# A change to a kernel

A Trainium2 kernel in raw Bass. Each change is traced through the code before it is run; then its result is given, and at the end why.

## The inputs

From the reference program:

~~~python
kernel_name = 'mk_seq_postln_d1_jaxref_r4_96e495'
~~~

The reference program's inputs, by name, type and shape:

~~~text
L0_attn_hidden_states: float32 [8, 512, 256]
L0_attn_w_qkv: float32 [1024, 256]
L0_attn_w_gated: float32 [512, 256]
L0_attn_w_proj: float32 [256, 512]
L0_attn_decay: float32 [8]
L0_ffn_gate_w: float32 [8, 256]
L0_ffn_fc1_w: float32 [8, 1024, 256]
L0_ffn_fc1_b: float32 [8, 1, 1024]
L0_ffn_fc2_w: float32 [8, 1024, 256]
L0_ffn_fc2_b: float32 [8, 1, 256]
~~~

## The kernel

This version passes the check below. Parts that the changes do not touch are left out, as marked.

~~~python
from contextlib import ExitStack
import numpy as np
import concourse.bass as bass
from concourse import mybir
from concourse.alu_op_type import AluOpType as ALU
F32 = mybir.dt.float32
F32R = mybir.dt.float32r
BF16 = mybir.dt.bfloat16
I32 = mybir.dt.int32
U32 = mybir.dt.uint32
ACT = mybir.ActivationFunctionType
AX = mybir.AxisListType.X
P = 128
B, T, D = 8, 512, 256
NH, DK, DV = 8, 32, 64
VD = NH * DV
NC = T // P
N = B * T
TILES = N // P
KD = D // P
E, H, TOPK = 8, 1024, 2
CAP = TOPK * N // E
SLOTS = E * CAP
HB = H // P
UT = 512
UM = UT // P
UNITS = SLOTS // UT
# ... lines 28 to 30 left out
def need(eng, sem, value):
    if not isinstance(value, int) or value > 0:
        eng.wait_ge(sem, value)
def hold(eng, sem, value, held):
    if not isinstance(value, int) or value > 0:
        eng.wait_ge(sem, value)
        eng.sem_inc(held, 1)
class Chunk:
    def __init__(self, b, c, lag=0):
        self.c = (c - lag) % NC
        self.b = b + (c - lag) // NC
        self.n = self.b * NC + self.c
        self.live = not isinstance(self.n, int) or 0 <= self.n < TILES
        self.par = self.c % 2
    def uses(self):
        return self.b * (NC // 2) + self.c // 2
# ... lines 47 to 60 left out
def moe_layer(nc, xT, xk, wT, wpT, decay, gwT, w1T, b1, w2, b2, rope, consts, out):
    with ExitStack() as top:
        def dram(name, shape, dt=F32):
            return nc.dram_tensor(name, shape, dt, kind="Internal").ap()
        def sem(name):
            return top.enter_context(nc.semaphore(name))
        def sb(name, shape, dt=F32, ctx=top):
            return ctx.enter_context(nc.sbuf_tensor(name, shape, dt))
# ... lines 69 to 94 left out
        gather_first = [sem(f"gather_first{m}") for m in range(UM)]
# ... lines 96 to 99 left out
        act_held, dve_held, pool_held = (sem(f"{x}_held") for x in ("act", "dve", "pool"))
# ... lines 101 to 116 left out
        def sources(dve, table, table_spread, marks):
            def chain(instruction):
                in_turn(dve, instruction)
# ... lines 120 to 124 left out
            both = [ids_t[:, o, :, :].rearrange("p j c -> p (j c)") for o in range(2)]
# ... lines 126 to 140 left out
        one = attention(nc, sem, locals())
# ... lines 142 to 163 left out
def attention(nc, sem, v):
    xT, xk, wT, wpT, decay, gwT = (v[k] for k in ("xT", "xk", "wT", "wpT", "decay", "gwT"))
# ... lines 166 to 169 left out
    before = const[:, 128:256]
    with ExitStack() as ctx:
        def sb(name, shape, dt=F32):
            return ctx.enter_context(nc.sbuf_tensor(name, shape, dt))
# ... lines 174 to 177 left out
        wp_hi, wp_lo = (sb(f"wp_{x}", [P, VD // P, D + E], F32R) for x in ("hi", "lo"))
        w_raw = raw[:, 0:KD * W3].rearrange("p (k n) -> p k n", k=KD)
        wp_raw = raw[:, KD * W3:KD * W3 + VD * 2].rearrange("p (k n) -> p k n", n=D)
        gw = sb("gw", [P, KD, E])
        gw_mid = sb("gw_mid", [P, KD, E])
# ... lines 183 to 200 left out
        low_i = sb("low_i", [P, NC, TOPK], I32)
# ... lines 202 to 208 stand in the diff
        qk = sb("qk", [P, 2, 2 * D])
# ... lines 210 to 223 left out
        gt_hi, gt_lo = (sb(f"gt_{x}", [P, VD // P, P], F32R) for x in ("hi", "lo"))
# ... lines 225 to 231 left out
        best = sb("best", [P, 8])
        besti = sb("besti", [P, 8], U32)
# ... lines 234 to 238 left out
        slot = sb("slot", [P, NC, 2], I32)
        ps_qk = psum("ps_qk", [P, 512])
# ... lines 241 to 245 left out
        ps_y = psum("ps_y", [P, 512])
        at_mark = [rot_a[:, :], rot_b[:, :], qk[:, 0, :], qk[:, 1, :]]
        mark_low = [m[:, 0:2 * P].rearrange("p (j t) -> p j t", j=TOPK) for m in at_mark]
        mark_id, mark_spread = ([m[:, a:a + P].rearrange("p (j t) -> p j t", j=TOPK) for m in at_mark]
# ... lines 250 to 256 stand in the diff
        xhi_done v_out gate_done t_out square_done ghi_done gate_act
        xlo_done rotated qfade_done probs_done state_done ssum_done normed_done gated_done glo_done z_done
        zstat_done zmean_done x1_done best_done gate_dve besti_done hot_done slot_step count_done
        spread_set qk_sum kfade_done svar_done srstd_done zvar_done zrstd_done zshift_done state_c_done
        slot_done token_set""".split()
        s = {k: sem(k) for k in names}
        ids_sent, x1_saved, acc_saved = v["ids_sent"], v["x1_saved"], v["acc_saved"]
        w_in = [sem(f"w_in{j}") for j in range(4)]
        w_hi_done, w_lo_dve, w_lo_pool = sem("w_hi_done"), sem("w_lo_dve"), sem("w_lo_pool")
        nth_high = (1, 3, 2, 4)
        low_part = ((w_lo_dve, 1), (w_lo_dve, 2), (w_lo_pool, 1), (w_lo_pool, 2))
# ... lines 268 to 274 stand in the diff
        wp_rows = probs[:, 1, :, :].rearrange("p h t -> p (h t)").rearrange("p (k n) -> p k n", k=KD)
        def sync(sp):
            def load_columns(m):
                need(sp, s["xlo_done"], m.n - NC + 1)
                sp.dma_start(xt_raw[:, m.c], xT[:, :, bass.ds(m.n * P, P)]).then_inc(xt_in[m.c], 16)
# ... lines 280 to 287 stand in the diff
            sp.dma_start(dpow[:, 0:1], decay).then_inc(s["decay_in"], 16)
            load_columns(Chunk(0, 0))
# ... lines 290 to 292 left out
            sp.dma_start(gw[:, :, :], gwT).then_inc(s["gw_in"], 16)
# ... lines 294 to 300 left out
            sp.dma_start(probs[:, 0], bass.AP(rows, 257, [[1, P], [512, NH], [1, P]])).then_inc(s["fades_in"], 16)
            for j in range(4):
                sp.dma_start(fade_q[DK * j:DK * j + DK, :, :],
                             bass.AP(rows, 512 * j + 128, [[0, DK], [2048, 2], [1, P]])).then_inc(s["fades_in"], 16)
# ... lines 305 to 311 left out
            for j in range(TOPK):
                half = slot_ids[j * SLOTS:(j + 1) * SLOTS, :].rearrange("(p c) o -> p (c o)", p=P)
                sp.dma_start(half, blank[:, 0:SLOTS * 2 // P]).then_inc(s["ids_set"], 16)
            def step(b, c):
# ... lines 316 to 318 left out
                m = Chunk(b, c, 3)
                if m.live:
                    sp.wait_ge(s["x1_done"], m.n + 1)
                    sp.dma_start(x1_rows[bass.ds(m.n * P, P), :], x1[:, m.par, :]).then_inc(x1_saved[m.par], 16)
                    sp.dma_start(acc_rows[bass.ds(m.n * P, P), :], x1[:, m.par, :]).then_inc(acc_saved[m.par], 16)
# ... lines 324 to 333 stand in the diff
                            sp.wait_ge(*low_part[j])
# ... lines 335 to 337 left out
                    else:
                        half = slice(HB // 2 * (c - KD), HB // 2 * (c - KD + 1))
                        sp.dma_start(v["w2_raw"][:, half, :], v["w2"][0][:, half, :]).then_inc(v["expert_in"], 16)
# ... lines 341 to 355 left out
            steps(sp, step, end)
# ... lines 357 to 363 stand in the diff
                raw, high, _ = parts[j]
                act.activation(high, raw, ACT.Copy).then_inc(w_hi_done, 1)
            def proj_out(k):
                act.wait_ge(s["gate_pe"], k + 2)
                act.activation(wp_rows[:, k, :], ps_y[:, :], ACT.Copy).then_inc(s["gate_act"], 1)
            split_x(Chunk(0, 0))
# ... lines 370 to 375 left out
            def step(b, c):
# ... lines 377 to 382 left out
                if m.live:
                    act.wait_ge(s["g_done"], m.n + 1)
# ... lines 385 to 433 left out
            def end():
# ... lines 435 to 437 left out
                act.wait_ge(s["ids_turned"], 1)
# ... lines 439 to 442 left out
        def tensor(pe):
# ... lines 444 to 447 left out
            def three(out_, a_hi, a_lo, b_hi, b_lo, last, first=True):
                pe.matmul(out_, a_hi, b_hi, start=first, stop=False, skip_group_check=True)
                pe.matmul(out_, a_hi, b_lo, start=False, stop=False, skip_group_check=True)
                return pe.matmul(out_, a_lo, b_hi, start=False, stop=last, skip_group_check=True)
# ... lines 452 to 461 left out
            def product(m1):
# ... lines 463 to 470 left out
                if m1.c > 0:
                    pe.wait_ge(s["qfade_done"], m1.b * (NC - 1) + m1.c)
                    pe.wait_ge(s["state_done"], m1.b * (NC - 1) + m1.c)
                    for g in range(2):
                        o = pe.matmul(ps_o[:, 256 * g:256 * g + 256], q_fade[:, m1.par, g, :], state[:, m1.par, g, :],
                                      start=False, stop=g == 1, skip_group_check=True)
                o.then_inc(s["o_done"], 1)
            def counts(m3):
                pe.matmul(ps_qk[:, 0:16], before_b[:, :], hot[:, m3.par, :], start=True, stop=True)
                pe.matmul(ps_qk[:, 16:32], ones_b[:, :], hot[:, m3.par, :], start=True, stop=True).then_inc(s["c_done"], 1)
# ... lines 481 to 499 stand in the diff
                o.then_inc(s["n_done"], 1)
            def fill(out_, marks, k):
                for j in range(TOPK):
                    c = slice(SLOTS // P * j, SLOTS // P * j + SLOTS // P)
                    o = pe.matmul(out_[:, c], mark_low[k][:, j, :], marks[k][:, j, :], start=k == 0 and j == 0,
                                  stop=k == NC - 1 and j == TOPK - 1, skip_group_check=True)
                return o
            def step(b, c):
                m0, m1, m2, m3 = (Chunk(b, c, lag) for lag in range(4))
                if m0.live:
                    if isinstance(m0.n, int) and m0.n == 1:
# ... lines 511 to 517 stand in the diff
                if m1.live:
                    product(m1)
                if m0.live:
# ... lines 521 to 523 left out
                    project(ps_g, m0, 2 * D + VD).then_inc(s["g_done"], 1)
# ... lines 525 to 541 left out
                    o.then_inc(s["t_done"], 1)
                if m3.live:
# ... lines 544 to 549 stand in the diff
                    pe.wait_ge(s["gate_act"], 2)
                    for i in range(VD // P):
                        for k in range(KD):
                            o = pe.matmul(ps_y[:, E * i:E * i + E], wp_rows[:, k, P * i:P * i + P], gw_mid[:, k, :],
# ... lines 554 to 567 left out
                if m0.live:
# ... lines 569 to 571 left out
                    for g in range(2):
                        for j in range(4):
                            r = slice(DK * j, DK * j + DK)
                            o = pe.matmul(ps_s[:, j, P * g:P * g + P], qk_t[r, m0.par, 2 + g, :], qk_t[r, m0.par, g, :],
# ... lines 576 to 582 stand in the diff
                    pe.wait_ge(s["t_out"], m0.n + 1)
                    turn_gated(m1)
            def busy(times):
                for _ in range(times):
                    pe.matmul(ps_mix[:, 512:1024], w_hi[:, 0, 0:P], w_hi[:, 0, 0:512], start=True, stop=True)
            def end():
                a, b, c = (Chunk(B - 1, c) for c in range(1, NC))
                pe.wait_ge(s["rotated"], 2 * TILES)
                pe.wait_ge(s["count_done"], a.n)
                pe.matmul(ps_iota, ones_b[:, :], before_b[:, :], start=True, stop=True).then_inc(s["iota_out"], 1)
                product(c)
                pe.wait_ge(s["hot_done"], a.n + 1)
                counts(a)
                out_proj(b)
                busy(12)
# ... lines 598 to 601 left out
                pe.wait_ge(s["iota_set"], 2)
# ... lines 603 to 609 left out
                t.then_inc(s["ids_turned"], 1)
                pe.wait_ge(s["mark_pool"], 1)
                fill(table, mark_id, 0).then_inc(v["table_done"], 1)
# ... lines 613 to 615 left out
                for k in range(1, NC - 1):
                    pe.wait_ge(s["mark_pool"], k + 1)
                    fill(table, mark_id, k).then_inc(v["table_done"], 1)
# ... lines 619 to 629 stand in the diff
        def vector(dve):
            def split_x(m):
                dve.wait_ge(s["xhi_done"], m.n + 1)
                dve.tensor_tensor(xt_lo[:, m.c], xt_raw[:, m.c], xt_hi[:, m.c].bitcast(F32), ALU.subtract)\
                   .then_inc(s["xlo_done"], 1)
            def chain(instruction):
                v["in_turn"](dve, instruction)
# ... lines 637 to 649 left out
            def split_weights(j):
                raw, high, low = parts[j]
                dve.wait_ge(w_hi_done, nth_high[j])
                dve.tensor_tensor(low, raw, high.bitcast(F32), ALU.subtract).then_inc(w_lo_dve, 1)
# ... lines 654 to 677 left out
            def rotate(m, first):
# ... lines 679 to 682 left out
                dve.tensor_tensor(rot_a[:, :], ps_qk[:, :], cos_t[:, m.c, :], ALU.mult).then_inc(s["rotated"], 1)
                pairs = [t.rearrange("p (f two) -> p f two", two=2)
                         for t in (rot_b[:, :], ps_qk[:, :], sin_t[:, m.c, :])]
                dve.tensor_tensor(pairs[0], pairs[1][:, :, ::-1], pairs[2], ALU.mult).then_inc(s["rotated"], 1)
            def setup(n):
                if n == 0:
                    split_x(Chunk(0, 1))
                    dve.wait_ge(s["fades_in"], 16 * 5)
# ... lines 691 to 698 stand in the diff
                if n == 2:
                    dve.wait_ge(s["gate_act"], 3)
                    dve.tensor_tensor(wp_lo[:, :, D:D + E], ps_y[:, 0:4 * E].rearrange("p (k e) -> p k e", e=E),
                                      wp_hi[:, :, D:D + E].bitcast(F32), ALU.subtract).then_inc(s["gate_dve"], 1)
# ... lines 703 to 707 left out
            def norm(m):
                dve.wait_ge(s["srstd_done"], m.n + 1)
                need(dve, s["gated_done"], m.n)
                dve.tensor_tensor(normed[:, :].rearrange("p (h c) -> p h c", h=NH),
                                  ps_o[:, :].rearrange("p (h c) -> p h c", h=NH),
                                  srstd[:, m.par, :].unsqueeze(2).to_broadcast([P, NH, DV]), ALU.mult)\
                   .then_inc(s["normed_done"], 1)
                dve.wait_ge(s["normed_done"], m.n + 1)
                dve.wait_ge(s["gate_done"], m.n + 1)
# ... lines 717 to 722 stand in the diff
                dve.tensor_tensor(place[:, :], ps_qk[:, 0:16], count[:, :], ALU.add).then_inc(s["slot_step"], 1)
                dve.wait_ge(s["slot_step"], 5 * m.n + 1)
                dve.tensor_tensor(count[:, :], ps_qk[:, 16:32], count[:, :], ALU.add).then_inc(s["count_done"], 1)
            def total(m):
# ... lines 727 to 732 stand in the diff
                dve.wait_ge(s["z_done"], m.n + 1)
                dve.bn_stats(zstat[:, m.par, :], z[:, m.par, :]).then_inc(s["zstat_done"], 1)
            def moments(m):
                hold(dve, s["zstat_done"], m.n + 1, v["dve_held"])
# ... lines 737 to 747 left out
            def new_state(m):
# ... lines 749 to 754 left out
                else:
                    for g in range(2):
                        o = dve.scalar_tensor_tensor(new[:, g, :], old[:, g, :], fade_c[:, g:g + 1], part[:, g, :],
# ... lines 758 to 767 stand in the diff
                dve.tensor_tensor(hot[:, m.par, :].rearrange("p (j e) -> p j e", e=E), iota8,
                                  besti[:, 0:2].unsqueeze(2).to_broadcast([P, 2, E]), ALU.is_equal)\
# ... lines 770 to 796 left out
            def step(b, c):
                m0, m1, m2, m3, m4 = (Chunk(b, c, lag) for lag in range(5))
# ... lines 799 to 810 left out
                if m4.live:
                    slots(m4)
                if m3.live:
                    shift(m3)
# ... lines 815 to 826 stand in the diff
                    v["low_weights"](dve, (2 * c, 2 * c + 1) if c < NC - 1 else ())
            def cut(m):
                dve.wait_ge(s["slot_done"], m.n + 1)
                chain(dve.tensor_scalar(low_i[:, m.c, :], slot[:, m.c, :], P - 1, None, ALU.bitwise_and))
                dve.tensor_copy(low_f[:, m.c, :], low_i[:, m.c, :])
                dve.tensor_tensor(high_f[:, m.c, :], slot[:, m.c, :], low_i[:, m.c, :], ALU.subtract)\
                   .then_inc(s["cut_done"], 1)
            def mark_spread_of(m):
                dve.wait_ge(s["spread_set"], m.n + 1)
                dve.wait_ge(s["cut_done"], m.c + 1)
                for j in range(TOPK):
                    c = slice(SLOTS // P * j, SLOTS // P * j + SLOTS // P)
                    o = dve.tensor_scalar(mark_spread[m.c][:, j, :], iota_high[:, c], high_f[:, m.c, j:j + 1],
                                          token[:, m.c, j, 1:2], ALU.is_equal, ALU.mult)
                o.then_inc(s["mark_dve"], 1)
            def end():
# ... lines 843 to 852 left out
                dve.wait_ge(s["iota_out"], 1)
                dve.tensor_copy(iota[:, :], ps_iota).then_inc(s["iota_set"], 1)
                dve.tensor_scalar(iota_high[:, :], ps_iota, float(P), None, ALU.mult).then_inc(s["iota_set"], 1)
# ... lines 856 to 878 left out
                dve.wait_ge(s["last_id_set"], 1)
                dve.wait_ge(s["cut_done"], NC)
                dve.wait_ge(s["iota_set"], 2)
# ... lines 882 to 887 left out
                o.then_inc(s["mark_dve"], 1)
# ... lines 889 to 894 stand in the diff
            steps(dve, step, end)
        def gpsimd(pool):
# ... lines 897 to 905 left out
            pool.tensor_scalar(last_id[:, :, :], token0, -float(N), None, ALU.add).then_inc(s["last_id_set"], 1)
            def split_weights(j):
                raw, high, low = parts[j]
                pool.wait_ge(w_hi_done, nth_high[j])
                pool.tensor_tensor(low, raw, high.bitcast(F32), ALU.subtract).then_inc(w_lo_pool, 1)
# ... lines 911 to 915 left out
            def rotated_sum(m):
                need(pool, s["t_done"], m.n - 1)
                pool.wait_ge(s["rotated"], 2 * m.n + 2)
                pool.tensor_tensor(qk[:, m.par, :], rot_a[:, :], rot_b[:, :], ALU.add).then_inc(s["qk_sum"], 1)
# ... lines 920 to 927 left out
            def norm_root(m):
                hold(pool, s["ssum_done"], m.n + 1, v["pool_held"])
                pool.tensor_scalar(svar[:, :], ssum[:, m.par, :], EPS, None, ALU.add).then_inc(s["svar_done"], 1)
# ... lines 931 to 943 left out
            def row_root(m):
                hold(pool, s["zmean_done"], m.n + 1, v["pool_held"])
                pool.tensor_scalar(zvar[:, :], zmean[:, m.par, 1:2], EPS, None, ALU.add).then_inc(s["zvar_done"], 1)
                need(pool, s["x1_done"], m.n - 1)
                pool.wait_ge(s["zvar_done"], m.n + 1)
                pool.tensor_tensor(zrstd[:, m.par, :], zvar[:, :], half_neg[:, 0:1], ALU.pow)\
                    .then_inc(s["zrstd_done"], 1)
# ... lines 951 to 960 left out
            def step(b, c):
                m0, m1, m2, m3 = (Chunk(b, c, lag) for lag in range(4))
# ... lines 963 to 982 left out
            def mark(m):
# ... lines 984 to 989 left out
                o.then_inc(s["mark_pool"], 1)
            def mark_spread_of(m):
                hold(pool, s["spread_set"], m.n + 1, v["pool_held"])
                for j in range(TOPK):
                    col = slice(SLOTS // P * j, SLOTS // P * j + SLOTS // P)
                    o = pool.tensor_scalar(mark_spread[m.c][:, j, :], iota_high[:, col], high_f[:, m.c, j:j + 1],
                                           token[:, m.c, j, 1:2], ALU.is_equal, ALU.mult)
                o.then_inc(s["mark_pool"], 1)
            def end():
                first, a, b, c = (Chunk(B - 1, c) for c in range(NC))
                norm_root(c)
                row_root(b)
                pool.wait_ge(s["t_done"], TILES)
                pool.wait_ge(s["last_id_set"], 1)
# ... lines 1004 to 1013 stand in the diff
    w1T, w2, out = (v[k] for k in ("w1T", "w2", "out"))
# ... lines 1015 to 1021 left out
    UE = UNITS // E
# ... lines 1023 to 1025 left out
    EARLY = UNITS - UE
    GROUP = 4
    GROUPS = TILES // GROUP
    STAT_SLOT = 5
    APPLY_SLOT = 8
    with ExitStack() as ctx:
        def sb(name, shape, dt=F32):
            return ctx.enter_context(nc.sbuf_tensor(name, shape, dt))
# ... lines 1034 to 1066 left out
        turned xhi xlo fc1_done relu_done hhi_done hlo_done fc2_half fc2_done
        picked_in picked_out rows_scaled half_set
        fstat_done fmean_done fstep frstd_done fshift_done fin_done fin_last gen_saved
        late_scaled late_sum lstat_done lmean_done lstep lrstd_done lshift_done late_done late_saved""".split()
        s = {k: sem(k + "_2") for k in names}
# ... lines 1072 to 1078 stand in the diff
                unit(0, q, False)
            with eng.Fori(1, E // 2 - 1) as i:
# ... lines 1081 to 1083 left out
                unit(E // 2 - 1, q, True)
        def early_added(eng):
# ... lines 1086 to 1091 stand in the diff
                sp.dma_start(w2_raw, w2[bass.ds(e, 1)].rearrange("a p k n -> (a p) k n")).then_inc(expert_in, 16)
            early_added(sp)
# ... lines 1094 to 1100 stand in the diff
                sp.dma_start(out[g * span:(g + 1) * span, :].rearrange("(p a) d -> p a d", p=P), acc_all[:, g])\
                    .then_inc(s["gen_saved"], 16)
            sp.wait_ge(s["gen_saved"], 16 * GROUPS)
            sp.wait_ge(s["late_saved"], 16 * UE * UM)
        def scalar(act):
# ... lines 1106 to 1116 left out
            def relu(e, u, k):
# ... lines 1118 to 1121 left out
                if late:
                    act.wait_ge(s["fc2_done"], g - 2)
# ... lines 1124 to 1141 left out
            def scale(u, par, nth):
                if isinstance(u, int) and u == 0:
                    act.wait_ge(s["tables_set"], 4)
                for m in range(UM):
                    if m % 2 == 0:
                        act.wait_ge(rows_done[par], 2 * nth + m // 2 + 1)
                    act.activation(rows_out[:, par, m, :], rows_out[:, par, m, :], ACT.Copy,
                                   scale=share[:, bass.ds(u * UM + m, 1)]).then_inc(s["rows_scaled"], 1)
# ... lines 1150 to 1154 left out
            def unit(i, q, last):
                u, e = i * PAIR + q, i * 2 + q // UE
                for k in range(2, HB + 2):
# ... lines 1158 to 1165 left out
                    if last and q >= UE:
                        slot = (q - UE) * HB + k - 2
# ... lines 1168 to 1176 left out
        def tensor(pe):
            def three(out_, a_hi, a_lo, b_hi, b_lo, last, first):
                pe.matmul(out_, a_hi, b_hi, start=first, stop=False, skip_group_check=True)
                pe.matmul(out_, a_hi, b_lo, start=False, stop=False, skip_group_check=True)
                return pe.matmul(out_, a_lo, b_hi, start=False, stop=last, skip_group_check=True)
# ... lines 1182 to 1189 left out
            def fc1(e, u, par, ue, k):
                g = u * HB + k
                if k == 0 and ue == 0:
                    pe.wait_ge(v["wlo_done"], (e + 1) * HB)
# ... lines 1194 to 1201 left out
            def fc2(e, u, par, ue, k, before):
# ... lines 1203 to 1212 left out
                o.then_inc(s["fc2_done"], 1)
            pe.wait_ge(v["ids_out"], 1)
            def turn_half(h):
                for m in (2 * h, 2 * h + 1):
                    pe.wait_ge(v["gather_first"][m], 16)
# ... lines 1218 to 1221 left out
            def fc1_half(h):
                pe.wait_ge(s["xlo"], h + 1)
                t = slice(HALF * h, HALF * h + HALF)
                for k in range(2):
                    c = slice(P * k, P * k + P)
                    for d in range(KD):
                        o = three(ps_h[k][:, t], w1_hi[0][:, d, c], w1_lo[0][:, d, c], xg_hi[:, 0, d, t], xg_lo[:, 0, d, t],
                                  h == 1 and d == KD - 1, h == 0 and d == 0)
                    if h == 1:
                        o.then_inc(s["fc1_done"], 1)
# ... lines 1232 to 1240 stand in the diff
            fc1_half(1)
            def unit(i, q, last):
                u = i * PAIR + q
                for k in range(2, HB + 2):
                    if k < HB:
# ... lines 1246 to 1252 left out
        def vector(dve):
            def weights(e, par, piece):
                dve.wait_ge(v["whi_done"], e * HB + piece + 1)
                c = slice(P * piece, P * piece + P)
                dve.tensor_tensor(w1_lo[par][:, :, c], w1_raw[:, :, c], w1_hi[par][:, :, c].bitcast(F32), ALU.subtract)
                dve.tensor_tensor(w2_lo[par][:, piece, :], w2_raw[:, piece, :], w2_hi[par][:, piece, :].bitcast(F32),
                                  ALU.subtract).then_inc(v["wlo_done"], 1)
            def turned(u, par):
                for k in range(KD):
                    dve.wait_ge(s["xhi"], KD * u + k + 1)
                    dve.tensor_tensor(xg_lo[:, par, k, :], ps_x[:, UT * k:UT * k + UT], xg_hi[:, par, k, :].bitcast(F32),
                                      ALU.subtract).then_inc(s["xlo"], 1)
# ... lines 1265 to 1273 left out
            def chain(instruction):
                v["in_turn"](dve, instruction)
            dve.wait_ge(v["ids_added"], 2)
            for h in range(2):
                t = slice(HALF * h, HALF * h + HALF)
                dve.wait_ge(s["xhi"], h + 1)
                dve.tensor_tensor(xg_lo[:, 0, :, t], ps_x[:, UT * h:UT * h + UT].rearrange("p (k t) -> p k t", k=KD),
                                  xg_hi[:, 0, :, t].bitcast(F32), ALU.subtract).then_inc(s["xlo"], 1)
# ... lines 1282 to 1295 left out
            chain(dve.tensor_tensor(part_b[:, :], spare[:, :, :].rearrange("p e k -> p (e k)"), is_empty[:, :], ALU.mult))
            dve.tensor_tensor(acc_at[:, :], chosen[:, :], part_b[:, :], ALU.add).then_inc(s["tables_set"], 1)
            chain(dve.tensor_scalar(is_empty[:, :], is_empty[:, :], SKIP, None, ALU.mult))
            dve.tensor_tensor(out_at[:, :], chosen[:, :], is_empty[:, :], ALU.add).then_inc(s["tables_set"], 1)
            dve.wait_ge(s["lead_set"], 1)
# ... lines 1301 to 1307 stand in the diff
                    hold(dve, s["fstat_done"], GROUP * g + a + 1, v["dve_held"])
# ... lines 1309 to 1314 left out
            def normalise_last(g):
                dve.wait_ge(s["fshift_done"], g // 2 + 1)
                a = GROUP - 1
                dve.tensor_scalar(acc_all[:, g, a, :], acc_all[:, g, a, :], frstd[:, g, a:a + 1], fshift[:, g, a:a + 1],
                                  ALU.mult, ALU.add).then_inc(s["fin_last"], 1)
            def late_total(n, half):
                for m in (2 * half, 2 * half + 1):
                    at = (EARLY + n) * UM + m
                    dve.scalar_tensor_tensor(rows_out[:, n, m, :], ps_out[n][:, D * m:D * m + D], share[:, at:at + 1],
                                             late_in[:, n, m, :], ALU.mult, ALU.add).then_inc(s["late_sum"], 1)
# ... lines 1325 to 1331 left out
            def unit(i, q, last):
                u = i * PAIR + q
                for k in range(2, HB + 2):
# ... lines 1335 to 1342 left out
                    if last and q >= UE:
# ... lines 1344 to 1349 stand in the diff
                        if 0 <= at < GROUPS - 1:
                            normalise_last(at)
# ... lines 1352 to 1362 stand in the diff
                    return
                need(dve, scattered[q % 2], (i * (PAIR // 2) + q // 2) * 16 * UM)
                bias = b2_all[:, bass.ds(i * 2 + q // UE, 1), :].to_broadcast([P, 2, D])
                for m in range(0, UM, 2):
                    if m == 0:
                        dve.wait_ge(s["fc2_half"], u + 1)
                    else:
                        dve.wait_ge(s["fc2_done"], (u + 1) * HB)
                    dve.tensor_tensor(rows_out[:, q % 2, m:m + 2, :],
                                      ps_out[q % 2][:, D * m:D * m + 2 * D].rearrange("p (m d) -> p m d", m=2),
                                      bias, ALU.add).then_inc(rows_done[q % 2], 1)
            pairs(dve, unit)
            dve.wait_ge(scattered[1], 16 * UM * EARLY // 2)
            dve.wait_ge(late_in_done[1], 16 * UM)
            dve.wait_ge(s["fc2_half"], UNITS)
            late_total(1, 0)
            late_survey(1, 0)
            dve.wait_ge(s["fc2_done"], UNITS * HB)
            late_total(1, 1)
            late_survey(1, 1)
        def gpsimd(pool):
            def gather(u, par):
                if isinstance(u, int) and u < 2:
                    rows = source[:, u * UM:u * UM + UM]
                else:
                    rows = source_u[:, par, :]
                    hold(pool, s["turned"], KD * (u - 1), v["pool_held"])
                    pool.tensor_copy(rows, source[:, bass.ds(u * UM, UM)]).then_inc(s["picked_in"], 1)
                    hold(pool, s["picked_in"], u - 1, v["pool_held"])
                for m in range(UM):
                    pool.indirect_dma_start(rows_in[:, par, m, :], None, x1_rows,
                                            bass.IndirectOffsetOnAxis(ap=rows[:, m:m + 1], axis=0))\
                        .then_inc(v["gather_first"][m] if isinstance(u, int) and u == 0 else gathered[par], 16)
            def add_rows(u, par, nth):
# ... lines 1397 to 1399 left out
                pool.tensor_copy(acc_at_u[:, par, :], acc_at[:, bass.ds(u * UM, UM)]).then_inc(s["picked_out"], 1)
                hold(pool, s["picked_out"], u + 1, v["pool_held"])
                for m in range(UM):
                    hold(pool, s["rows_scaled"], u * UM + m + 1, v["pool_held"])
                    pool.indirect_dma_start(acc_rows, bass.IndirectOffsetOnAxis(ap=acc_at_u[:, par, m:m + 1], axis=0),
                                            rows_out[:, par, m, :], None, compute_op=ALU.add).then_inc(scattered[par], 16)
            def gather_late(n, parts):
                for m in parts:
                    at = (EARLY + n) * UM + m
                    pool.indirect_dma_start(late_in[:, n, m, :], None, acc_rows,
                                            bass.IndirectOffsetOnAxis(ap=source[:, at:at + 1], axis=0),
                                            compute_op=ALU.add).then_inc(late_in_done[n], 16)
# ... lines 1412 to 1417 left out
            def late_root(n):
                hold(pool, s["lmean_done"], UM * (n + 1), v["pool_held"])
                pool.tensor_scalar(lvar[:, n, :], lmean[:, n, :, 1], EPS, None, ALU.add).then_inc(s["lstep"], 1)
                pool.tensor_scalar(lshift[:, n, :], lmean[:, n, :, 0], -1.0, None, ALU.mult).then_inc(s["lstep"], 1)
                pool.wait_ge(s["lstep"], 2 * n + 1)
                pool.tensor_tensor(lrstd[:, n, :], lvar[:, n, :], minus_half[:, 0, :], ALU.pow).then_inc(s["lrstd_done"], 1)
                pool.wait_ge(s["lstep"], 2 * n + 2)
                pool.wait_ge(s["lrstd_done"], n + 1)
                pool.tensor_tensor(lshift[:, n, :], lshift[:, n, :], lrstd[:, n, :], ALU.mult)\
                    .then_inc(s["lshift_done"], 1)
# ... lines 1428 to 1437 left out
            for k in range(2):
                pool.wait_ge(x1_saved[k], 16 * TILES // 2)
            gather(0, 0)
            gather(1, 1)
            for k in range(2):
                pool.wait_ge(v["acc_saved"][k], 16 * TILES // 2)
# ... lines 1444 to 1459 left out
            for par in range(2):
                hold(pool, scattered[par], 16 * UM * EARLY // 2, v["pool_held"])
            gather_late(0, range(UM))
            for k in range(GROUPS // 2):
# ... lines 1464 to 1472 stand in the diff
        return {"sync": sync, "scalar": scalar, "tensor": tensor, "vector": vector, "gpsimd": gpsimd}
# ... lines 1474 to 1530 left out
~~~

## The check

Each version is built for the chip and then run in the instruction-level simulator with its race detector on. The run must end, and the outputs must be finite and agree with the reference within bounds. A version can fail by a data race, a semaphore race, a deadlock, NaN or inf, wrong values, a read of memory that it has not written, or a refusal by the build. The simulator fills memory that was never written with NaN and refuses most reads of bytes that still belong to an earlier tile.

## Change 1, to the kernel above

~~~diff
--- before.py
+++ after.py
@@ -202,7 +202,9 @@
         low_f, high_f = (sb(f"{x}_f", [P, NC, TOPK]) for x in ("low", "high"))
         xt_raw = sb("xt_raw", [P, NC, KD, P])
         xt_hi, xt_lo = (sb(f"xt_{x}", [P, NC, KD, P], F32R) for x in ("hi", "lo"))
-        x_again = sb("x_again", [P, 2, KD, P])
+        gw_two = sb("gw_two", [P, KD, 2 * E], F32R)
+        lead_x = sb("lead_x", [P, NC, E])
+        logit = sb("logit", [P, 2, E])
         x_tok = sb("x_tok", [P, NC, D])
         rot_a = sb("rot_a", [P, 2 * D])
         rot_b = sb("rot_b", [P, 2 * D])
@@ -250,7 +252,7 @@
                                 for a in (2 * P, 3 * P))
         ps_ids, ps_iota = ps_mix[:, 0:2 * P], ps_qk[:, P:2 * P]
         table, table_spread = ps_mix[:, 1024:1024 + P], ps_mix[:, 1536:1536 + P]
-        names = """sp_held iota_out iota_set cut_done mark_pool mark_dve last_id_set ids_turned
+        names = """gx_done gx_out iota_out iota_set cut_done mark_pool mark_dve last_id_set ids_turned
         const_in decay_in fades_in fade_set gw_in ids_set
         centred drow_ready fixed small_set zero_set
         qk_done v_done g_done t_done s_done o_done u_done n_done y_done c_done gate_pe
@@ -268,7 +270,6 @@
         rope_in = [sem(f"rope_in{c}") for c in range(2)]
         xt_in = [sem(f"xt_in{c}") for c in range(NC)]
         xk_in = [sem(f"xk_in{c}") for c in range(NC)]
-        again_in = [sem(f"again_in{c}") for c in range(2)]
         col = [slice(512 * j, 512 * j + 512) for j in range(3)]
         parts = [(w_raw[:, :, c], w_hi[:, :, c], w_lo[:, :, c]) for c in col]
         parts.append((wp_raw, wp_hi[:, :, 0:D], wp_lo[:, :, 0:D]))
@@ -280,8 +281,6 @@
             def load_rows(m):
                 need(sp, s["z_done"], m.n - NC + 1)
                 sp.dma_start(x_tok[:, m.c, :], xk[bass.ds(m.n * P, P), :]).then_inc(xk_in[m.c], 16)
-            def load_again(m):
-                sp.dma_start(x_again[:, m.par], xT[:, :, bass.ds(m.n * P, P)]).then_inc(again_in[m.par], 16)
             def load_rope(c):
                 for t, row in ((cos_t, 0), (sin_t, 1)):
                     sp.dma_start(t[:, c, :], rope[row][:, c, :]).then_inc(rope_in[min(c, 1)], 16)
@@ -324,10 +323,6 @@
                     m = Chunk(m.b + 1, m.c)
                     if m.live:
                         load_rows(m)
-                m = Chunk(b, c)
-                if m.live:
-                    hold(sp, s["y_done"], m.n - 1, s["sp_held"])
-                    load_again(m)
                 if isinstance(b, int) and b == 1:
                     if c == 0:
                         for j in range(4):
@@ -357,7 +352,7 @@
         def scalar(act):
             def split_x(m):
                 act.wait_ge(xt_in[m.c], (m.b + 1) * 16)
-                need(act, s["g_done"], m.n - NC + 1)
+                need(act, s["gx_done"], m.n - NC + 1)
                 act.activation(xt_hi[:, m.c], xt_raw[:, m.c], ACT.Copy).then_inc(s["xhi_done"], 1)
             def split_weights(j):
                 act.wait_ge(w_in[j], 16)
@@ -481,19 +476,24 @@
             def out_proj(m2):
                 pe.wait_ge(s["glo_done"], m2.n + 1)
                 need(pe, s["z_done"], m2.n)
-                need(pe, s["besti_done"], m2.n)
                 weights_ready(m2, 3)
                 if isinstance(m2.n, int) and m2.n == 0:
                     pe.wait_ge(s["gate_act"], 3)
                     pe.wait_ge(s["gate_dve"], 2)
                 for k in range(VD // P):
-                    three(ps_y[:, 0:D + E], gt_hi[:, k, :], gt_lo[:, k, :], wp_hi[:, k, :], wp_lo[:, k, :],
-                          False, k == 0)
-                pe.wait_ge(again_in[m2.par], m2.uses() * 16 + 16)
+                    o = three(ps_y[:, 0:D + E], gt_hi[:, k, :], gt_lo[:, k, :], wp_hi[:, k, :], wp_lo[:, k, :],
+                              k == VD // P - 1, k == 0)
+                o.then_inc(s["y_done"], 1)
+            def gate_of_x(m0):
+                if isinstance(m0.n, int) and m0.n == 0:
+                    pe.wait_ge(s["gate_dve"], 1)
+                pe.wait_ge(s["rotated"], 2 * m0.n + 2)
                 for k in range(KD):
-                    o = pe.matmul(ps_y[:, D:D + E], x_again[:, m2.par, k, :], gw_mid[:, k, :], start=False,
+                    pe.matmul(ps_qk[:, 64:64 + 2 * E], xt_hi[:, m0.c, k, :], gw_two[:, k, :], start=k == 0, stop=False,
+                              skip_group_check=True)
+                    o = pe.matmul(ps_qk[:, 64:64 + E], xt_lo[:, m0.c, k, :], gw_two[:, k, 0:E], start=False,
                                   stop=k == KD - 1, skip_group_check=True)
-                o.then_inc(s["y_done"], 1)
+                o.then_inc(s["gx_done"], 1)
             def turn_gated(m1):
                 for i in range(4):
                     o = pe.transpose(ps_t[:, P * i:P * i + P], gated[:, m1.par, P * i:P * i + P], ident)
@@ -511,7 +511,7 @@
                         pe.wait_ge(s["gate_act"], 1)
                         turn_proj(1)
                     pe.wait_ge(s["xlo_done"], m0.n + 1)
-                    need(pe, s["rotated"], 2 * m0.n)
+                    need(pe, s["gx_out"], m0.n)
                     need(pe, s["count_done"], m0.n - 3)
                     weights_ready(m0, 0)
                     project(ps_qk[:, :], m0, 0).then_inc(s["qk_done"], 1)
@@ -544,6 +544,8 @@
                     pe.wait_ge(s["hot_done"], m3.n + 1)
                     pe.wait_ge(s["rotated"], 2 * m0.n + 2)
                     counts(m3)
+                if m0.live and not (isinstance(m0.n, int) and m0.n == 0):
+                    gate_of_x(m0)
                 if m2.live:
                     out_proj(m2)
                 if isinstance(m0.n, int) and m0.n == 1:
@@ -576,7 +578,7 @@
                                           start=True, stop=True)
                     o.then_inc(s["s_done"], 1)
                 if isinstance(m0.n, int) and m0.n == 0:
-                    pe.wait_ge(s["gate_dve"], 1)
+                    gate_of_x(m0)
                     turn_proj(0)
                 if m1.live:
                     pe.wait_ge(s["gated_done"], m1.n + 1)
@@ -619,11 +621,10 @@
                 busy(8)
                 pe.wait_ge(s["mark_dve"], 1)
                 fill(table, mark_id, NC - 1).then_inc(v["table_done"], 1)
-                for k in range(NC):
-                    if k < 2:
-                        pe.wait_ge(s["mark_pool"], NC + k)
-                    else:
-                        pe.wait_ge(s["mark_dve"], k)
+                pe.wait_ge(s["mark_pool"], NC)
+                fill(table_spread, mark_spread, 0)
+                for nth, k in enumerate((2, 1, 3)):
+                    pe.wait_ge(s["mark_dve"], nth + 2)
                     o = fill(table_spread, mark_spread, k)
                 o.then_inc(v["table_done"], 1)
             steps(pe, step, end)
@@ -691,8 +692,11 @@
                     dve.tensor_copy(fade[:, :, :], probs[:, 0, :, ::-1]).then_inc(s["fade_set"], 1)
                     dve.wait_ge(s["fade_set"], 1)
                     dve.wait_ge(s["gate_pe"], 1)
-                    dve.tensor_tensor(gw_mid[:, :, :], gw[:, :, :], ps_y[:, 480:480 + E].unsqueeze(1).to_broadcast([P, KD, E]),
-                                      ALU.subtract).then_inc(s["gate_dve"], 1)
+                    chain(dve.tensor_tensor(gw_mid[:, :, :], gw[:, :, :],
+                                            ps_y[:, 480:480 + E].unsqueeze(1).to_broadcast([P, KD, E]), ALU.subtract))
+                    chain(dve.tensor_copy(gw_two[:, :, 0:E], gw_mid[:, :, :]))
+                    dve.tensor_tensor(gw_two[:, :, E:2 * E], gw_mid[:, :, :], gw_two[:, :, 0:E].bitcast(F32), ALU.subtract)\
+                       .then_inc(s["gate_dve"], 1)
                 if n == 1:
                     split_x(Chunk(0, 2))
                     split_x(Chunk(0, 3))
@@ -717,6 +721,10 @@
                 need(dve, s["n_done"], m.n - 1)
                 dve.tensor_tensor(gated[:, m.par, :], normed[:, :], gate[:, m.par, :], ALU.mult)\
                    .then_inc(s["gated_done"], 1)
+            def lead_of_x(m):
+                dve.wait_ge(s["gx_done"], m.n + 1)
+                dve.tensor_tensor(lead_x[:, m.c, :], ps_qk[:, 64:64 + E], ps_qk[:, 64 + E:64 + 2 * E], ALU.add)\
+                   .then_inc(s["gx_out"], 1)
             def place_sums(m):
                 dve.wait_ge(s["c_done"], m.n + 1)
                 need(dve, s["count_done"], m.n)
@@ -727,6 +735,7 @@
                 dve.wait_ge(s["y_done"], m.n + 1)
                 dve.wait_ge(xk_in[m.c], (m.b + 1) * 16)
                 need(dve, s["x1_done"], m.n - 1)
+                dve.tensor_tensor(logit[:, m.par, :], ps_y[:, D:D + E], lead_x[:, m.c, :], ALU.add)
                 dve.tensor_tensor(z[:, m.par, :], ps_y[:, 0:D], x_tok[:, m.c, :], ALU.add)\
                    .then_inc(s["z_done"], 1)
             def survey(m):
@@ -758,10 +767,11 @@
                                                      ALU.mult, ALU.add)
                 o.then_inc(s["state_c_done"], 1)
             def best_two(m):
-                dve.max(best[:, :], ps_y[:, D:D + E]).then_inc(s["best_done"], 1)
+                dve.wait_ge(s["z_done"], m.n + 1)
+                dve.max(best[:, :], logit[:, m.par, :]).then_inc(s["best_done"], 1)
             def best_at(m):
                 hold(dve, s["best_done"], m.n + 1, v["dve_held"])
-                dve.max_index(besti[:, :], best[:, :], ps_y[:, D:D + E]).then_inc(s["besti_done"], 1)
+                dve.max_index(besti[:, :], best[:, :], logit[:, m.par, :]).then_inc(s["besti_done"], 1)
             def chosen(m):
                 dve.wait_ge(s["besti_done"], m.n + 1)
                 need(dve, s["c_done"], m.n - 1)
@@ -815,12 +825,18 @@
                     spread(m3)
                 if m1.live:
                     norm(m1)
+                if m0.live and not (isinstance(m0.n, int) and m0.n == 0):
+                    dve.wait_ge(s["gx_done"], m0.n + 1)
                 if m3.live:
                     place_sums(m3)
+                if m0.live and not (isinstance(m0.n, int) and m0.n == 0):
+                    lead_of_x(m0)
                 if m0.live and m0.c < NC - 1:
                     new_state(m0)
                 if m0.live:
                     decayed(m0)
+                if isinstance(m0.n, int) and m0.n == 0:
+                    lead_of_x(m0)
                 if m2.live:
                     stats(m2)
                 if isinstance(b, int) and b == B - 1:
@@ -889,6 +905,7 @@
                 spread(c)
                 mark_spread_of(b)
                 def mark_last():
+                    mark_spread_of(a)
                     mark_spread_of(c)
                     v["low_weights"](dve, (HB - 2, HB - 1))
                 v["sources"](dve, table, table_spread, mark_last)
@@ -1004,10 +1021,9 @@
                 pool.wait_ge(s["iota_set"], 2)
                 mark(first)
                 mark(a)
+                row_root(c)
                 mark(b)
-                row_root(c)
                 mark_spread_of(first)
-                mark_spread_of(a)
             steps(pool, step, end)
         return {"sync": sync, "scalar": scalar, "tensor": tensor, "vector": vector, "gpsimd": gpsimd}
 def experts(nc, sem, v):
@@ -1072,7 +1088,7 @@
         rows_done = [sem(f"rows_done{i}") for i in range(2)]
         gathered = [sem(f"gathered{i}") for i in range(2)]
         scattered = [sem(f"scattered{i}") for i in range(2)]
-        acc_in = [sem(f"acc_in{g}") for g in range(GROUPS // 2)]
+        acc_in = [sem(f"acc_in{g}") for g in range(GROUPS // 2 + 1)]
         late_in_done = [sem(f"late_in_done{i}") for i in range(UE)]
         def pairs(eng, unit):
             for q in range(PAIR):
@@ -1086,6 +1102,8 @@
             for par in range(2):
                 eng.wait_ge(scattered[par], 16 * UM * EARLY // 2)
         def sync(sp):
+            for m in range(UM):
+                sp.wait_ge(v["gather_first"][m], 16)
             with sp.Fori(1, E) as e:
                 sp.wait_ge(v["wlo_done"], e * HB)
                 sp.dma_start(w1_raw, w1T[bass.ds(e, 1)].rearrange("a p k n -> (a p) k n")).then_inc(expert_in, 16)
@@ -1094,7 +1112,7 @@
             span = GROUP * P
             for g in range(GROUPS):
                 sp.dma_start(acc_all[:, g], acc_rows[g * span:(g + 1) * span, :].rearrange("(p a) d -> p a d", p=P))\
-                    .then_inc(acc_in[g // 2], 16)
+                    .then_inc(acc_in[min(g, g // 2 + 1)], 16)
             for g in range(GROUPS):
                 sp.wait_ge(s["fin_done"], (GROUP - 1) * (g + 1))
                 sp.wait_ge(s["fin_last"], g + 1)
@@ -1232,9 +1250,9 @@
             def busy(times):
                 for _ in range(times):
                     pe.matmul(ps_out[1][:, 0:512], v["w1_hi0"][:, 0, 0:P], v["w1_hi0"][:, 0, 0:512], start=True, stop=True)
-            busy(9)
+            busy(7)
             turn_half(0)
-            busy(6)
+            busy(3)
             turn_half(1)
             pe.wait_ge(v["wlo_done"], HB)
             fc1_half(0)
@@ -1301,7 +1319,7 @@
             dve.tensor_scalar(share[:, :], lead[:, :], 0.5, 0.5, ALU.mult, ALU.add).then_inc(s["tables_set"], 1)
             dve.wait_ge(bias_in, 32)
             def survey(g):
-                dve.wait_ge(acc_in[g // 2], 32)
+                dve.wait_ge(acc_in[min(g, g // 2 + 1)], 16 if g < 2 else 32)
                 for a in range(GROUP):
                     dve.bn_stats(fstat[:, g, a, :], acc_all[:, g, a, :]).then_inc(s["fstat_done"], 1)
                 for a in range(GROUP):
@@ -1344,6 +1362,12 @@
                         slot = (q - UE) * HB + k - 2
                         if 0 <= slot - STAT_SLOT < GROUPS:
                             survey(slot - STAT_SLOT)
+                        if slot == STAT_SLOT + GROUPS:
+                            dve.wait_ge(late_in_done[0], 16 * UM)
+                            dve.wait_ge(scattered[0], 16 * UM * EARLY // 2)
+                            dve.wait_ge(s["fc2_done"], (UNITS - 1) * HB)
+                            for half in range(2):
+                                late_total(0, half)
                         at = slot - STAT_SLOT - 2
                         if at in range(0, GROUPS, 2):
                             shift(at // 2)
@@ -1352,11 +1376,6 @@
                         if at == GROUPS - 2:
                             normalise_last(GROUPS - 1)
                         if slot == STAT_SLOT + GROUPS:
-                            dve.wait_ge(late_in_done[0], 16 * UM)
-                            dve.wait_ge(scattered[0], 16 * UM * EARLY // 2)
-                            dve.wait_ge(s["fc2_done"], (UNITS - 1) * HB)
-                            for half in range(2):
-                                late_total(0, half)
                             for half in range(2):
                                 late_survey(0, half)
                 if last and q >= UE:
@@ -1464,9 +1483,9 @@
                 gather_late(1, (k,))
                 root(k)
             late_root(0)
+            late_root(1)
             hold(pool, s["gen_saved"], 16 * GROUPS, v["pool_held"])
             save_late(0, 0)
-            late_root(1)
             save_late(0, 1)
             save_late(1, 0)
             save_late(1, 1)
~~~

### Trace

1. Hunks in order.
   - Buffers: `x_again` goes; `gw_two`, `lead_x` and `logit` come.
   - Semaphores: `sp_held` and `again_in` go; `gx_done` and `gx_out` come.
   - sync: `load_again` is removed.
   - scalar: `split_x` waits on `gx_done` instead of `g_done`.
   - tensor: `out_proj` loses the gate matmuls and the `besti_done` wait; `gate_of_x` writes `ps_qk[:, 64:80]`; the qk projection waits on `gx_out`; spread fills run 0, 2, 1, 3.
   - vector: `gw_two` is built; `lead_of_x` is added; `total` writes `logit`; max and max_index read `logit`; the step gains a `gx_done` wait; `mark_spread_of(a)` moves here from gpsimd.
   - gpsimd: `row_root(c)` moves before `mark(b)`.
   - experts: `acc_in` becomes 5 semaphores, sync waits on `gather_first`, the busy counts fall, `late_total(0)` moves up and `late_root(1)` moves up.

2. Space. `x_again` held 2·2·128·4 = 2048 bytes per partition. The new tiles take 128 + 128 + 64 = 320 bytes, so the total falls.

3. `gw_two`. `chain(...gw_mid...)`, `chain(dve.tensor_copy(gw_two[:, :, 0:E]...))` and the subtract write all 16 columns per k before `gate_dve` reaches 1. `gate_of_x` at n = 0 does `pe.wait_ge(s["gate_dve"], 1)` first. That wait also stands in for the one removed ahead of `turn_proj(0)`. Written before read.

4. `gate_of_x` numerics. At k = 0 the first matmul has start=True over columns 64:80 and the second adds into 64:72; k = 1 adds to both. Columns 64:72 hold hi·hi + lo·hi, and 72:80 hold hi·lo. The start clears the bank's written bits, but by the Trainium skill's PSUM page only bits are cleared, so the finished counts in 0:32 keep their data.

5. Reuse of `xt_hi` and `xt_lo`. For chunk 4, scalar waits `gx_done >= 1`, set by the last matmul of `gate_of_x(0)`. It is issued after the g projection, and the skill says matmuls complete in program order. `xt_lo` is rewritten only after `xhi_done`, so it follows too.

6. Could the DVE's early `gx_done` wait deadlock? In a middle step with n = 10, PE issues counts(7), which needs `hot_done` 8, then `gate_of_x(10)`, which needs `rotated` 22. The old `place_sums(7)` already waited for counts(7). PE adds only `gate_of_x` in between, and its waits are met by then. At n = 0 `lead_of_x` follows `decayed`, and PE issues the scores before `gate_of_x`. No cycle in the printed lines; the rest of the scalar order is left out.

7. `logit`. `total` waits `y_done`, then writes `logit` and z, and the z instruction increments `z_done`. `best_two` waits `z_done >= n+1`, and the VectorE queue is strict FIFO. `out_proj(n+1)` waits `z_done >= n+1`, after both `ps_y` reads, so dropping `besti_done` is covered: max no longer reads PSUM.

8. `lead_x`. It is written at step n and read by `total(n)` at step n+2. Between them `project(n+1)` waits `gx_out >= n+1` and the rotation follows `qk_done`, which closes it for n up to 30. For chunk 31 the read is in the tail, where many VectorE instructions intervene.

9. Is `lead_of_x` legal? `dve.tensor_tensor(lead_x..., ps_qk[:, 64:64 + E], ps_qk[:, 64 + E:64 + 2 * E], ALU.add)` has both tensor inputs in PSUM. The skill's PSUM page says a VectorE instruction may take at most one, and that given two the chip reads the second as zeros without an error. This breaks a hardware rule. Whether the builder refuses it or the simulator models it is not in the printed lines. If modelled, the x·gw_lo term disappears and some top-2 choices could move.

10. Bank order of `ps_qk` in the loop. Counts, `gate_of_x`, `place_sums` and `lead_of_x` share one 2 KiB bank. VectorE waits `gx_done` before `place_sums`, so no PE write to the bank overlaps those reads. The next PE write is the qk projection of n+1, behind `need(pe, s["gx_out"], m0.n)`. Ordered for n = 0 to 30.

11. After chunk 31 no projection follows. What orders the next PE write to `ps_qk`? `end()` does `pe.wait_ge(s["rotated"], 2 * TILES)`, `pe.wait_ge(s["count_done"], a.n)` with a.n = 29, then the `ps_iota` matmul into `ps_qk[:, 128:256]`. `count_done` = 29 comes from `place_sums(28)`, and `lead_of_x(31)` is the next VectorE work after it. Neither wait covers its read of columns 64:80.

12. Do other PE waits in the last step cover it? `out_proj(29)` waits `glo_done` 30 and `z_done` 29, and the latter is `total(28)` of the step before. `turn_gated(30)` waits `gated_done` 31, from `norm` before `place_sums`, and `t_out` is scalar's. `product(c)` comes after the iota matmul. The printed lines leave the PE write and the VectorE read of one bank and the same quadrants unordered. The columns are disjoint, but the skill says a different address in the same bank and quadrant still collides. In time, `out_proj` and the scores lie between them, so actual overlap is unlikely; an ordering check would still see it.

13. Tail marks. `mark_pool` reaches 3 marks + 1 spread = 4 = NC. `mark_dve` goes 1 (id), 2 (b), 3 (a), 4 (c), and PE fills k = 2, 1, 3 at 2, 3, 4. Start is at k = 0 and stop at k = 3. The counts agree.

14. `row_root(c)` before `mark(b)` needs `out_proj(c)` issued ahead of the fill that waits `mark_pool` 3. That call falls in left-out lines, which sit before that fill.

15. `acc_in`, GROUPS = 8: the indices are 0, 1, 2, 2, 3, 3, 4, 4, with waits 16, 16, then 32. Consistent. `late_root(1)` depends on `late_survey(1)`, which needs no `save_late`. `late_total(0)` keeps its three waits.

16. Weighing. The bookkeeping closes throughout. Two places stay open: two PSUM inputs in `lead_of_x`, whose treatment by the build is unknown, and the iota matmul with no wait on `gx_out` 32. The second is the kind of bank ordering the `count_done` wait before iota gives the counts, so a data race is the slightly likelier failure, with a pass close behind.

Verdict before the run: it fails with a data race (chance of passing: 46 in 100).

### Result

The version was refused by the build.

~~~text
AssertionError: tensor_tensor: in0 and in1 cannot both be in PSUM; an instruction reads at most one non-scalar input from PSUM (copy one to SBUF first)
  line 912, in vector: steps(dve, step, end)
  line 50, in steps: step(b, c)
  line 839, in step: lead_of_x(m0)
  line 726, in lead_of_x: dve.tensor_tensor(lead_x[:, m.c, :], ps_qk[:, 64:64 + E], ps_qk[:, 64 + E:64 + 2 * E], ALU.add)\
~~~

## Trying a fix

Step 9 found this: the assertion on in0 and in1 names `lead_of_x`, line 726, whose inputs are `ps_qk[:, 64:64 + E]` and `ps_qk[:, 64 + E:64 + 2 * E]`. One half must reach SBUF first. Steps 11 and 12's missing wait before `ps_iota` is mended too.

~~~diff
--- before.py
+++ after.py
@@ -512,5 +512,5 @@
                         turn_proj(1)
                     pe.wait_ge(s["xlo_done"], m0.n + 1)
-                    need(pe, s["gx_out"], m0.n)
+                    need(pe, s["gx_out"], 2 * m0.n)
                     need(pe, s["count_done"], m0.n - 3)
                     weights_ready(m0, 0)
@@ -592,4 +592,5 @@
                 pe.wait_ge(s["rotated"], 2 * TILES)
                 pe.wait_ge(s["count_done"], a.n)
+                pe.wait_ge(s["gx_out"], 2 * TILES)
                 pe.matmul(ps_iota, ones_b[:, :], before_b[:, :], start=True, stop=True).then_inc(s["iota_out"], 1)
                 product(c)
@@ -724,5 +725,7 @@
             def lead_of_x(m):
                 dve.wait_ge(s["gx_done"], m.n + 1)
-                dve.tensor_tensor(lead_x[:, m.c, :], ps_qk[:, 64:64 + E], ps_qk[:, 64 + E:64 + 2 * E], ALU.add)\
+                dve.tensor_copy(lead_x[:, m.c, :], ps_qk[:, 64:64 + E]).then_inc(s["gx_out"], 1)
+                dve.wait_ge(s["gx_out"], 2 * m.n + 1)
+                dve.tensor_tensor(lead_x[:, m.c, :], ps_qk[:, 64 + E:64 + 2 * E], lead_x[:, m.c, :], ALU.add)\
                    .then_inc(s["gx_out"], 1)
             def place_sums(m):
~~~

Each add now has one PSUM input, and the copy is awaited before `lead_x` is read back. `gx_out` rises by two per chunk, so the projection waits for 2n and the tail for 64, which `lead_of_x(31)` supplies before the VectorE tail. That wait also orders chunk 31's read before the iota matmul. No space or semaphore is added. The remaining risk is a fault elsewhere in the change, in left-out tail code or the moved marks, that the build refusal hid. Chance of passing: 80 in 100.

The patched version passed the check.

The run confirms that the split add builds and passes, though the patched version was not run on a chip. The patch cures the refused operands and keeps the change's design. It adds one VectorE instruction and one VectorE wait per chunk, and one wait in the TensorE tail. No run tested the tail wait for 64 alone, so whether the check needs it is not proven.

## Why change 1 failed

The deciding rule is in the build's message and on the PSUM page of the Trainium skill: a VectorE instruction may take at most one non-scalar tensor input from PSUM. Before the change the gate product was accumulated into `ps_y[:, D:D + E]` by the matmuls themselves. VectorE had no halves to add, and `dve.max` read that slice as its only tensor input.

On a chip. The build refuses this version, so no program exists and nothing reaches a chip.

The trace in hindsight. Step 9 found the offending line and the rule, but left open whether the build refuses it and turned to simulated values. Step 16 then ranked a possible race above it. An operand breach stands on every schedule, and a build check comes before any race detector, so a refusal by the build should have led.

Steps 11 and 12 describe a real gap in the printed lines. The patched version adds a wait there, but the refused version was never simulated, so no run shows that the race would have been reported.

Step 7 holds because `best_two` waits on `z_done`, which the z instruction carries, and that instruction follows the `logit` write in a strict FIFO queue. The FIFO order alone would not be enough: the skill says the drain does not make a same-engine read-after-write safe. Step 8's intervening instructions for chunk 31 are likewise not a semaphore wait, though the skill reports that one intervening op removed the staleness it measured.

Step 14 places `out_proj(c)` before the fill without a printed call, but the inference is sound: every left-out line of the tensor `end()` comes before the fill that waits for `mark_pool` 3, and the rest of that function is printed.

To carry over. When a change adds a VectorE two-input instruction that reads PSUM, check the memory of each tensor input: two slices of one PSUM tensor are two PSUM inputs. Rank a broken operand rule, which a build check can refuse before any race detector runs, above a possible race.
